# A change to a kernel

A Trainium2 kernel in raw Bass. Each change is traced through the code before it is run; then its result is given, and at the end why.

## The inputs

The reference program's inputs, by name, type and shape:

~~~text
x: float32 [6250, 256]
src: int32 [100000]
dst: int32 [100000]
L0_gnn_W1: float32 [6, 256, 256]
L0_gnn_b1: float32 [6, 256]
L0_gnn_g1: float32 [6, 256]
L0_gnn_be1: float32 [6, 256]
L0_gnn_W2: float32 [6, 256, 256]
L0_gnn_b2: float32 [6, 256]
L0_gnn_g2: float32 [6, 256]
L0_gnn_be2: float32 [6, 256]
L0_mix_kln_weight: float32 [8, 1, 32]
L0_mix_kln_bias: float32 [8, 1, 32]
L0_mix_vln_weight: float32 [8, 1, 32]
L0_mix_vln_bias: float32 [8, 1, 32]
L0_ffn_Wr: float32 [256, 8]
L0_ffn_br: float32 [8]
L0_ffn_W1: float32 [8, 256, 256]
L0_ffn_b1: float32 [8, 256]
L0_ffn_g1: float32 [8, 256]
L0_ffn_be1: float32 [8, 256]
L0_ffn_m1: float32 [8, 256]
L0_ffn_v1: float32 [8, 256]
L0_ffn_W2: float32 [8, 256, 256]
L0_ffn_b2: float32 [8, 256]
L0_ffn_g2: float32 [8, 256]
L0_ffn_be2: float32 [8, 256]
L0_ffn_m2: float32 [8, 256]
L0_ffn_v2: float32 [8, 256]
L0_ffn_Wo: float32 [8, 256, 256]
L0_ffn_bo: float32 [8, 256]
~~~

## The kernel

This version passes the check below. Parts that the changes do not touch are left out, as marked.

~~~python
import concourse.bass as bass
from concourse import mybir
from contextlib import ExitStack
P = 128
LANES = 16
def gps_layer(nc, N, E, x, src, dst, dst_next, base, gnn_w1, gnn_w2, gnn_par, mix_par, ffn_w, ffn_par, ffn_wr, ffn_br,
              ffn_bo, out):
    fp32, i32 = mybir.dt.float32, mybir.dt.int32
    bf16, i16, u8, f32r = mybir.dt.bfloat16, mybir.dt.int16, mybir.dt.uint8, mybir.dt.float32r
    ALU, ACT, AX = mybir.AluOpType, mybir.ActivationFunctionType, mybir.AxisListType
    D = gnn_w1.shape[3]
    FB = D // P
# ... lines 13 to 16 left out
    NT = (N + P - 1) // P
    NP = NT * P
    CT = 7
    NC = NT // CT
# ... lines 21 to 23 left out
    TA, TB = 4, 3
    NA, NB = TA * P, TB * P
    PAD = NP - N
    EJ = 4
    ET = src.shape[1]
    S = NC
# ... lines 30 to 36 stand in the diff
    NG = ET // GJ
    G0, G1 = ST // GJ, GS // GJ
    N1 = S * G1
    GPS = len(QS)
    NGR = S * GPS
    BJ = 2
    BW = 24
    BU = AT // BJ
    NBLD = S * BU
    BR = 3
    HB = [(0, 17), (17, 33), (33, 49)]
    BC = len(HB)
# ... lines 49 to 54 stand in the diff
    REAL = (E + P - 1) // P
    EPS_LN, EPS_BN, EPS_STD, EPS_FFN = 1e-5, 1e-5, 1e-5, 1e-3
    assert NC * CT == NT and S * ST == ET and TA + TB == CT and GS % GJ == 0 and ST % GJ == 0 and AT % BJ == 0
    assert PAD < HN and HN <= 512 and N - (NT - 1) * P > 0 and UW <= 512 and HB[-1][1] == NT
    assert all((b - a) * BW <= 512 for a, b in HB) and W1G > NDG and W1G + 2 * NC - 4 >= (S - 1) * G1 + QS[1] + 2
    assert all((b - a) * GJ <= 12 for a, b in zip(QS, QS[1:] + [G1]))
    y_table = nc.dram_tensor("y_table", (NP, D), fp32).ap()
    adjacency = nc.dram_tensor("adjacency", (S, NC, P, CT * UW), u8).ap()
    xn_cols = nc.dram_tensor("xn_cols", (P, FB, NP), fp32).ap()
    x_t = x.rearrange("(t p) f -> p t f", p=P)
    y_t = y_table.rearrange("(t p) f -> p t f", p=P)
    ds = bass.ds
    ctx = ExitStack()
    with ctx:
        def sb(name, shape, dt=fp32):
            return ctx.enter_context(nc.sbuf_tensor(name, shape, dt))
# ... lines 71 to 80 stand in the diff
        BIG = sb("BIG", [P, BIG_BYTES // 4])
        def at(start, size, dt=fp32):
            assert start + size <= BIG_BYTES
            a = BIG[:, start // 4:(start + size) // 4]
            return a if dt == fp32 else a.bitcast(dt)
        def f32r_at(name, shape, address):
            return nc.alloc_sbuf_tensor_at(name, shape, f32r, offset=address)
# ... lines 88 to 98 stand in the diff
        place = [0]
        def temp(n, dt=fp32, width=4):
            start, place[0] = place[0], place[0] + n * width
            return at(start, n * width, dt)
        dst_i, brow_i, dnx_i = (temp(ET, i32) for _ in range(3))
        dst_f, outside, brow_f, dnx_f, bad = (temp(ET) for _ in range(5))
        shi_i, slo_i = (temp(DT, i32) for _ in range(2))
        shi_f, rp, low_, fits = (temp(DT) for _ in range(4))
        gb_f, gmin_f, sb_f = temp(NG), temp(NG), temp(S)
        off_f, off_bad = temp(NBLD), temp(NBLD)
        xin = [temp(CT * D).rearrange("p (t f) -> p t f", f=D)]
        assert place[0] <= X_BYTES
        place[0] = YC_AT
        wide = temp(BR * BJ * NT * BW, bf16, 2).rearrange("p (i j n) -> p i j n", i=BR, j=BJ)
        assert place[0] <= YC_AT + YC_BYTES
        place[0] = YC_AT + YC_BYTES
        srcoh = temp(BR * BJ * P, bf16, 2).rearrange("p (i j n) -> p i j n", i=BR, j=BJ)
        key, slo = temp(DT), temp(DT)
        assert place[0] <= AC_AT
        place[0] = AC_AT
        xn2 = [temp(CT * D).rearrange("p (t f) -> p t f", f=D) for _ in range(2)]
        assert place[0] <= LD_AT
        place[0] = LD_AT
        xin.append(temp(CT * D).rearrange("p (t f) -> p t f", f=D))
# ... lines 123 to 135 stand in the diff
        h1T = G[:, 0:FB * CN].rearrange("p (b n) -> p b n", b=FB)
        h2T = G[:, FB * CN + X * D:2 * FB * CN + X * D].rearrange("p (b n) -> p b n", b=FB)
        bo_b = G[:, FB * CN:FB * CN + X * D].rearrange("p (e f) -> p e f", e=X)
        xn = G[:, 6144 - CT * D:6144].rearrange("p (t f) -> p t f", f=D)
        mixin = [G[:, i * FB * CN:(i + 1) * FB * CN].rearrange("p (b n) -> p b n", b=FB) for i in range(2)]
        mrow = G[:, 0:4 * D].rearrange("p (k f) -> p k f", k=4)
        mxc = [G[:, (4 + i) * D:(5 + i) * D] for i in range(2)]
        msq, msum, mvec = (G[:, (6 + i) * D:(7 + i) * D] for i in range(3))
        rel = sb("rel", [P, ET])
# ... lines 145 to 147 left out
        sb_i = sb("sb_i", [P, S], i32)
        off_i = sb("off_i", [P, NBLD], i32)
        step_i = sb("step_i", [P, NBLD], i32)
        idx = sb("idx", [P, ET], i32)
# ... lines 152 to 172 left out
        iota = sb("iota", [P, P])
        wstart_i = sb("wstart_i", [P, NT], i32)
        wstart = sb("wstart", [P, NT])
# ... lines 176 to 191 left out
        wmx = sb("wmx", [P, 3, NT])
        wgt = sb("wgt", [P, NT, X])
        bank = [ctx.enter_context(nc.psum_tensor(f"bank{i}", [P, 512], fp32)) for i in range(8)]
        s_const, s_w1, s_w2, s_wf = (sem(f"s_{n}") for n in ("const", "w1", "w2", "wf"))
        s_x = [sem(f"s_xc{c}") for c in range(NC)]
        s_bo, s_xt, s_mp, s_lix, s_out = (sem(f"s_{n}") for n in ("bo", "xt", "mp", "lix", "out"))
        s_xs = [sem(f"s_xs{i}") for i in range(2)]
# ... lines 199 to 204 stand in the diff
        s_stray = [sem(f"s_stray{i}") for i in range(EJ)]
        s_held = sem("s_held")
        s_pool, s_poolv, s_viol, s_prep, s_flag, s_fp, s_fpsq = (
            sem(f"s_{n}") for n in ("pool", "poolv", "viol", "prep", "flag", "fp", "fpsq"))
        s_ln, s_lnsq, s_xn, s_tr, s_zx, s_zero = (sem(f"s_{n}") for n in ("ln", "lnsq", "xn", "tr", "zx", "zero"))
        s_h, s_y, s_rcA, s_rcD = (sem(f"s_{n}") for n in ("h", "y", "rcA", "rcD"))
        s_oh, s_gh, s_gl, s_mmq, s_ev, s_gt, s_add = (sem(f"s_{n}") for n in ("oh", "gh", "gl", "mmq", "ev", "gt", "add"))
        s_sh, s_sl, s_ac, s_dn, s_dad = (sem(f"s_{n}") for n in ("sh", "sl", "ac", "dn", "dad"))
        s_am, s_doh, s_dmm, s_aev = (sem(f"s_{n}") for n in ("am", "doh", "dmm", "aev"))
        s_lr, s_loh, s_lmm, s_lev, s_ltr, s_ladd = (sem(f"s_{n}") for n in ("lr", "loh", "lmm", "lev", "ltr", "ladd"))
        s_mv, s_msq, s_kv, s_kvadd, s_ms, s_msum, s_mf, s_mm = (
            sem(f"s_{n}") for n in ("mv", "msq", "kv", "kvadd", "ms", "msum", "mf", "mm"))
        s_par, s_z1, s_z1e, s_bst, s_bn, s_bnsq, s_bnr, s_a1, s_z2, s_z2e = (
            sem(f"s_{n}") for n in ("par", "z1", "z1e", "bst", "bn", "bnsq", "bnr", "a1", "z2", "z2e"))
        s_h6, s_ftr, s_x2, s_logit, s_lgd, s_wv, s_wexp, s_fh, s_fe, s_fo, s_fb, s_fa = (
            sem(f"s_{n}") for n in ("h6", "ftr", "x2", "logit", "lgd", "wv", "wexp", "fh", "fe", "fo", "fb", "fa"))
        block = ctx.enter_context(nc.Block())
        def hold(eng, s, value):
            eng.wait_ge(s, value)
            eng.sem_inc(s_held, 1)
# ... lines 225 to 233 left out
        SLOT_USES = [(N1 - q + RQ - 1) // RQ for q in range(RQ)]
        LAND_USES = [(NBLK - k + NL - 1) // NL for k in range(NL)]
        def first_layer(l):
            return isinstance(l, int) and l == 0
        def tile_of(n):
            return n // G1 * ST + n % G1 * GJ
        GROUPS = [(u * G1 + a, u * G1 + b - 1) for u in range(S) for a, b in zip(QS, QS[1:] + [G1])]
        GROUP_OF = [g for g, (a, b) in enumerate(GROUPS) for _ in range(a, b + 1)]
        def ends_group(n):
            return GROUP_OF[n] if 0 <= n < N1 and GROUPS[GROUP_OF[n]][1] == n else None
        CHUNKS = [4, 5, 6, 0, 1, 2, 3]
        def row_buffer(pos):
            return CHUNKS[pos % NRB] % NRB
        def stored(l, c):
            return ((l - 1) * len(range(c % NRB, NC, NRB)) + c // NRB + 1) * LANES
        def loaded(l, pos):
            i = row_buffer(pos)
            first = [p for p in range(NC) if row_buffer(p) == i]
            if first_layer(l):
# ... lines 253 to 260 stand in the diff
            if first_layer(l):
                return range(0)
            m = 2 * NBLK - PRE
            return range(PRE + min(n, NDG) * m // NDG, PRE + min(n + 1, NDG) * m // NDG)
        def builds_at(n):
            return range(min(n, N1 - 1) * NBLD // (N1 - 1), min(n + 1, N1 - 1) * NBLD // (N1 - 1))
        def w1_at(l, n):
            x_ = n - W1G
            return x_ if not first_layer(l) and 0 <= x_ < HALVES - 2 else None
        def pair_tiles(m):
            return 2 if m < YP - 1 else CT - 2 * (YP - 1)
        def group_bank(g):
            return bank[4 + g % 2]
        def build_bank(B, c):
            return bank[((0, 1, 6), (2, 3, 7))[B % 2][c]]
        def half_cols(c, h):
            return c * CN + h * HN, c * CN + (h + 1) * HN
        def z1_bank(h, fo):
            return bank[2 * h + fo]
        @block.sync
        def _(sp):
# ... lines 282 to 284 left out
            loads = [(dst_i, dst), (dnx_i, dst_next),
                     (brow_i[:, 0:REAL], dst[0:1, 0:REAL].rearrange("a t -> (a t)").partition_broadcast(P)),
                     (idx[:, :], src),
# ... lines 288 to 292 left out
            assert len(loads) == N_CONST
# ... lines 294 to 297 left out
            def store_rows(l, c):
                hold(sp, s_rcA, (l - 1) * NC + c + 1)
                hold(sp, s_rcD, ((l - 1) * NC + c + 1) * (YP - 1))
                sp.dma_start(y_t[:, c * CT:(c + 1) * CT, :], Rb[c % NRB]).then_inc(s_yd[c % NRB], LANES)
# ... lines 302 to 310 left out
            def load_block(l, k):
# ... lines 312 to 315 left out
                sp.dma_start(Land[k % NL].rearrange("p t w -> p (t w)"), adjacency[k % S, CHUNKS[k // S]]
                             ).then_inc(s_ap[k % NL], LANES)
# ... lines 318 to 322 left out
            def stray_indices(l):
# ... lines 324 to 326 left out
                with sp.If(strays):
                    with sp.Fori(0, LG) as g:
                        sp.wait_ge(s_ladd, 1 + (l * LG + g) * NT)
# ... lines 330 to 344 left out
            sp.wait_ge(s_fl[1], S // 2 * LANES)
# ... lines 346 to 349 left out
            sp.wait_ge(s_fl[0], (S + 1) // 2 * LANES)
            load_block(0, NL - 1)
            sp.wait_ge(s_mmq, N1)
# ... lines 353 to 369 left out
            sp.wait_ge(s_mmq, L * N1)
            sp.wait_ge(s_dn, L * 2 * NBLK)
# ... lines 372 to 388 left out
            t0 = (NC - 1) * CT
            sp.dma_start(out[t0 * P:(NT - 1) * P, :].rearrange("(t p) f -> p t f", p=P),
                         Xrow[:, t0:NT - 1, :]).then_inc(s_out, LANES)
            sp.dma_start(out[(NT - 1) * P:N, :], Xrow[0:P - PAD, NT - 1, :]).then_inc(s_out, LANES)
            sp.wait_ge(s_out, (NC + 1) * LANES)
        @block.gpsimd
        def _(pool):
# ... lines 396 to 400 left out
            nc.gpsimd.iota(iota_i[:, :], [[1, P]], base=0, channel_multiplier=0).then_inc(s_pool, 1)
            nc.gpsimd.iota(wstart_i[:, :], [[P, NT]], base=0, channel_multiplier=0).then_inc(s_pool, 1)
            nc.gpsimd.iota(gmin_i[:, :], [[CN, S], [0, G0]], base=0, channel_multiplier=0).then_inc(s_pool, 1)
            nc.gpsimd.iota(iota16, [[1, NT * BW]], base=0, channel_multiplier=0).then_inc(s_pool, 1)
# ... lines 405 to 414 left out
                pool.wait_ge(s_pool, 11 + side)
            def mix_sums():
                for r in range(NT):
                    hold(pool, s_mv, (r + 1) * N_MV)
                    if r > 0:
# ... lines 420 to 436 stand in the diff
                strays = pool.value_load(flag[0:1, 0:1], min_val=0, max_val=ET * P)
                with pool.If(strays):
                    with pool.Fori(0, LG) as g:
                        pool.wait_ge(s_ladd, 1 + (l * LG + g) * NT)
# ... lines 441 to 447 stand in the diff
                if first_layer(l):
                    for i in range(2):
                        hold(pool, s_xs[i], (NC + 1 - i) // 2 * LANES)
                    hold(pool, s_const, N_CONST * LANES)
                else:
                    for c in range(NC - NRB, NC):
                        hold(pool, s_yd[c % NRB], stored(l, c))
                general_pass(l)
                for n in range(N1):
# ... lines 457 to 463 left out
        def _(pe):
            mm, tr = nc.tensor.matmul, nc.tensor.transpose
            def transposes(q, rows, free):
                for k in range(CT):
# ... lines 468 to 473 left out
                    for b in range(FB):
                        last = tr(bank[(4 if k < TA else 6) + b][:, i * P:(i + 1) * P],
                                  rows[:, k, b * P:(b + 1) * P], ident[:, :])
                    if k in (TA - 1, CT - 1):
                        last.then_inc(s_tr, 1)
            def rows_of_h(l):
                for c in range(NC):
                    pe.wait_ge(s_h, (l - 1) * NC + c + 1)
                    for m in range(YP):
                        if c > 0 and m == 0:
                            pe.wait_ge(s_rcA, (l - 1) * NC + c)
                        elif c > 0:
                            pe.wait_ge(s_rcD, ((l - 1) * NC + c - 1) * (YP - 1) + m)
                        for i in range(pair_tiles(m)):
                            t = c * CT + 2 * m + i
                            for b in range(FB):
                                last = tr(bank[m][:, i * D + b * P:i * D + (b + 1) * P],
                                          Zt[:, b, t * P:(t + 1) * P], ident[:, :])
                        last.then_inc(s_y, 1)
            def quad(l, n):
                g, q = GROUP_OF[n], n % 2
                first, last_ = (n == e for e in GROUPS[g])
# ... lines 496 to 513 stand in the diff
                for b in range(FB):
                    last = tr(group_bank(g)[:, b * P:(b + 1) * P], grow[:, g % 2, b * P:(b + 1) * P], ident[:, :])
                last.then_inc(s_gt, 1)
            def general_pass(l):
                strays = pe.value_load(flag[0:1, 0:1], min_val=0, max_val=ET * P)
                with pe.If(strays):
                    with pe.Fori(0, LG) as g:
                        for j in range(EJ):
                            hold(pe, s_stray[j], (l * LG + g + 1) * LANES)
                        with pe.Fori(0, NT) as w:
# ... lines 524 to 530 stand in the diff
                            for b in range(FB):
                                last = tr(bank[7][:, b * P:(b + 1) * P], grow[:, 0, b * P:(b + 1) * P], ident[:, :])
                            last.then_inc(s_ltr, 1)
                    hold(pe, s_ladd, 1 + (l + 1) * LG * NT)
            def build_adjacency(B):
                u, q, i = B // BU, B % BU, B % BR
                d = pe.value_load(step_i[0:1, B:B + 1], min_val=0, max_val=BW - 1) if q else None
                for c, (h0, h1) in enumerate(HB):
# ... lines 539 to 541 left out
                    for j in range(BJ):
                        if c == 0:
                            pe.wait_ge(s_doh, B * 2 * BJ + 2 * (j + 1))
                        last = mm(dest, srcoh[:, i, j, :], wide[:, i, j, h0 * BW:h1 * BW],
                                  start=(j == 0), stop=(j == BJ - 1))
                        if q and j == 0:
                            k = (B - 1) % BR
                            mm(dest.rearrange("p (h w) -> p h w", w=BW)[:, :, 0], srcoh[:, k, BJ - 1, :],
# ... lines 550 to 552 left out
            def mix_products(r):
# ... lines 554 to 556 left out
                for b in range(FB):
                    last = mm(bank[7][:, D + b * P:D + (b + 1) * P], mxc[r % 2][:, b * P:(b + 1) * P],
                              mxc[r % 2][:, b * P:(b + 1) * P], start=True, stop=True)
                last.then_inc(s_kv, 1)
            def mix_totals():
                pe.wait_ge(s_msum, NT)
                pe.wait_ge(s_kvadd, NT)
                pe.wait_ge(s_mp, LANES)
                mm(bank[7][:, 0:D], ones[:, :], msum, start=True, stop=True)
                for b in range(FB):
                    f = slice(b * P, (b + 1) * P)
                    mm(bank[7][:, D + b:D + b + 1], msum[:, f], ones[:, 0:1], start=True, stop=True)
                    for k in range(2):
                        last = mm(bank[7][:, D + (k + 1) * FB + b:D + (k + 1) * FB + b + 1], mrow[:, k, f],
                                  ident[:, 0:1], start=True, stop=True)
                last.then_inc(s_mf, 1)
            def dense_half(l, x_):
                k, h = x_ // 2, x_ % 2
                pos = k // S
                if h == 0:
                    if k % S == 0:
                        pe.wait_ge(s_sl, l * NC + pos + 1)
                    if k >= 2:
                        pe.wait_ge(s_dad, (l * NBLK + k - 1) * FB)
                pe.wait_ge(s_ac, l * 2 * NBLK + x_ + 1)
                for i in range(CA) if h == 0 else range(CA, CT):
# ... lines 583 to 589 stand in the diff
                n0, n1 = half_cols(c, h)
                if h == 0:
                    pe.wait_ge(s_add, l * NGR + ((c + 1) * GPS + 1 if c < NC - 1 else NGR))
                if x_ == 0:
                    pe.wait_ge(s_dad, (l + 1) * NBLK * FB)
                    hold(pe, s_w1, (l + 1) * LANES)
                if x_ >= 2:
                    pe.wait_ge(s_z1e, l * HALVES + x_ - 1)
                for fo in range(FB):
                    for b in range(FB):
                        last = mm(z1_bank(h, fo)[:, 0:HN], W1[:, b, fo * P:(fo + 1) * P], Zt[:, b, n0:n1],
                                  start=(b == 0), stop=(b == FB - 1))
                    last.then_inc(s_z1, 1)
            def gather_stage(l):
# ... lines 604 to 606 left out
                for n in range(N1):
                    quad(l, n)
                    if first_layer(l):
# ... lines 610 to 618 left out
                if first_layer(l):
                    for k in range(NBLK):
# ... lines 621 to 624 left out
                    mix_products(NBLK - 1)
                    mix_totals()
                for x_ in range(0 if first_layer(l) else HALVES - 2, HALVES):
                    w1_half(l, x_)
            def w2_stage(l):
                hold(pe, s_w2, (l + 1) * LANES)
# ... lines 631 to 651 left out
            mm(bank[7][:, 0:2], ones[:, :], n_bad[:, :], start=True, stop=True).then_inc(s_viol, 1)
            pe.wait_ge(s_prep, N_PREP)
            mm(bank[7][:, 0:1], ones[:, :], n_out[:, :], start=True, stop=True).then_inc(s_prep, 1)
# ... lines 655 to 730 left out
        def _(act):
# ... lines 732 to 736 left out
            def evict_transposed(q, c, free):
                for a, (n, off, b0) in enumerate(((NA, 0, 4), (NB, NA, 6))):
                    act.wait_ge(s_tr, q * 2 + a + 1)
                    free(a)
                    for b in range(FB):
                        last = nc.scalar.copy(Zt[:, b, c * CN + off:c * CN + off + n], bank[b0 + b][:, 0:n])
# ... lines 743 to 749 left out
            def rows_of_h(l):
                affine(0, ACT.Relu, s_h)
                for c in range(NC):
                    if c >= NRB:
                        act.wait_ge(s_yd[c % NRB], stored(l, c - NRB))
                    act.wait_ge(s_y, ((l - 1) * NC + c) * YP + 1)
                    nc.scalar.copy(Rb[c % NRB][:, 0:2, :], bank[0][:, 0:2 * D].rearrange("p (t f) -> p t f", f=D)
# ... lines 757 to 759 left out
            def high_terms(l, pos):
                if pos >= 2:
                    act.wait_ge(s_dn, l * 2 * NBLK + (pos - 1) * 2 * S)
                if first_layer(l) or pos >= NRB:
                    act.wait_ge(s_rl[row_buffer(pos)], loaded(l, pos))
                else:
                    act.wait_ge(s_rcA, (l - 1) * NC + CHUNKS[pos] + 1)
# ... lines 767 to 784 stand in the diff
                act.wait_ge(s_z1, (l * HALVES + x_ + 1) * FB)
                for fo in range(FB):
                    last = nc.scalar.copy(Zt[:, fo, n0:n1], z1_bank(h, fo)[:, 0:HN])
                last.then_inc(s_z1e, 1)
            def bn_sqrt(n):
                act.wait_ge(s_bn, n * N_BN + FB + 1)
                af(bsd[:, :], bve[:, :], ACT.Sqrt).then_inc(s_bnsq, 1)
            def w2_stage(l):
                def evict(c):
                    for h in range(2):
                        n0, n1 = half_cols(c, h)
                        act.wait_ge(s_z2, (l * HALVES + 2 * c + h + 1) * FB)
                        for fo in range(FB):
                            last = nc.scalar.copy(Zt[:, fo, n0:n1], bank[2 * h + fo][:, 0:HN])
# ... lines 799 to 811 left out
            def clear_block(u):
                if u >= 2:
                    act.wait_ge(s_fl[u % 2], u // 2 * LANES)
                nc.scalar.copy(Aclear[u % 2], zero[:, 0:1].broadcast_to([P, NT * UW // 4])).then_inc(s_am, 1)
            def move_adjacency(B):
                u, q = B // BU, B % BU
                off = act.value_load(off_i[0:1, B:B + 1], min_val=0, max_val=UW - BW)
                if q == 0:
                    act.wait_ge(s_am, u + 1)
                for c, (h0, h1) in enumerate(HB):
# ... lines 822 to 824 left out
                    nc.scalar.copy(Abuf[u % 2][:, h0:h1, ds(off, BW)], build_bank(B, c)[:, 0:(h1 - h0) * BW].rearrange(
                        "p (h w) -> p h w", w=BW)).then_inc(s_aev, 1)
            def store_block(u):
                act.wait_ge(s_aev, (u + 1) * BU * BC)
                act.dma_start(adjacency[u].rearrange("c p w -> p c w"),
                              Abuf[u % 2].rearrange("p (c t) w -> p c (t w)", c=NC)).then_inc(s_fl[u % 2], LANES)
# ... lines 831 to 894 left out
            with act.Fori(0, NC) as c:
                for e in range(X):
                    for second, buf in enumerate((h1T, h2T)):
                        for h in range(2):
                            for fo in range(FB):
                                act.wait_ge(s_fh, (c * X + e) * 8 + 4 * second + 2 * h + fo + 1)
                                af(buf[:, fo, h * HN:(h + 1) * HN], bank[2 * h + fo][:, 0:HN], ACT.Relu,
# ... lines 902 to 904 left out
        def _(dve):
            V = nc.vector
            tt, tsc, stt = V.tensor_tensor, V.tensor_scalar, V.scalar_tensor_tensor
            dve.sem_inc(s_ladd, 1)
            dve.sem_inc(s_fa, 2)
            def steps(s, start, total):
                n = [0]
                def step(ins):
                    n[0] += 1
                    assert n[0] <= total
                    ins.then_inc(s, 1)
                    hold(dve, s, start + n[0])
                return step
            def layer_norm(q, rows, dest, free):
                for k in range(CT):
                    V.bn_stats(lst[:, k, :], rows(k)).then_inc(s_ln, 1)
                for k in range(CT):
                    hold(dve, s_ln, q * N_LN + k + 1)
                    V.bn_aggr(lmv[:, k, :], lst[:, k, :]).then_inc(s_ln, 1)
                dve.wait_ge(s_ln, q * N_LN + 2 * CT)
                tsc(lve[:, :], lmv[:, :, 1], EPS_LN, None, ALU.add).then_inc(s_ln, 1)
# ... lines 926 to 929 left out
                for k in range(CT):
                    tsc(dest[:, k, :], rows(k), lmv[:, k, 0:1], lrs[:, k:k + 1], ALU.subtract,
                        ALU.mult).then_inc(s_xn, 1)
            def copy_rows(l, c):
                if c >= NRB:
                    dve.wait_ge(s_yd[c % NRB], stored(l, c - NRB))
                for m in range(1, YP):
                    n = pair_tiles(m)
                    dve.wait_ge(s_y, ((l - 1) * NC + c) * YP + m + 1)
                    V.tensor_copy(Rb[c % NRB][:, 2 * m:2 * m + n, :], bank[m][:, 0:n * D].rearrange(
                        "p (t f) -> p t f", f=D)).then_inc(s_rcD, 1)
            def low_terms(l, pos):
                dve.wait_ge(s_sh, l * NC + pos + 1)
                tt(Ych[pos % 2][:, :, 1, :], Rb[row_buffer(pos)], Ych[pos % 2][:, :, 0, :].bitcast(fp32),
# ... lines 944 to 958 stand in the diff
                    dve.wait_ge(s_dmm, (B - BR + 2) * BC)
                for j in range(BJ):
                    t = B * BJ + j
                    tsc(srcoh[:, i, j, :], iota16[:, 0:P], slo[:, t:t + 1], None, ALU.is_equal).then_inc(s_doh, 1)
                    tsc(wide[:, i, j, :], iota16[:, :], key[:, t:t + 1], None, ALU.is_equal).then_inc(s_doh, 1)
            def mix_tile(r):
                step = steps(s_mv, r * N_MV, N_MV)
                hv = lambda a: a.rearrange("p (h c) -> p h c", c=HC)
                hb = lambda a: a.unsqueeze(2).broadcast_to([P, HEADS, HC])
# ... lines 968 to 971 left out
                step(tsc(mh[:, 0, :], mh[:, 0, :], 1.0 / HC, None, ALU.mult))
# ... lines 973 to 975 left out
                step(tt(hv(x_), hv(xm), hb(mh[:, 0, :]), ALU.subtract))
                step(tt(msq, x_, x_, ALU.mult))
                step(V.tensor_reduce(mh[:, 1, :], hv(msq), AX.X, ALU.add))
                dve.wait_ge(s_msq, r + 1)
                step(tsc(mh[:, 3, :], mh[:, 2, :], EPS_STD, None, ALU.add))
                step(V.reciprocal(mh[:, 0, :], mh[:, 3, :]))
                step(tt(hv(x_), hv(x_), hb(mh[:, 0, :]), ALU.mult))
            def mix_matrix():
# ... lines 984 to 987 left out
                step(V.tensor_copy(mcol[:, :, :], bank[7][:, D:D + 3 * FB].rearrange("p (k b) -> p k b", b=FB)))
                step(tt(mvec, wv, bank[7][:, 0:D], ALU.mult))
                step(stt(mvec, bv, float(N), mvec, ALU.mult, ALU.add))
                for b in range(FB):
                    m, f = kvacc[:, b, :], slice(b * P, (b + 1) * P)
                    step(tt(m, m, wv[:, f], ALU.mult))
                    step(stt(m, bv[:, f], mcol[:, 0, b:b + 1], m, ALU.mult, ALU.add))
                    step(tsc(m, m, mcol[:, 1, b:b + 1], None, ALU.mult))
                    step(stt(m, mvec[:, f], mcol[:, 2, b:b + 1], m, ALU.mult, ALU.add))
                    step(tt(m, m, headmask[:, :], ALU.mult))
                for b in range(FB):
                    last = tt(kvacc[:, b, :], kvacc[:, b, :], ident[:, :], ALU.add)
                last.then_inc(s_mm, 1)
            def add_mix_products(r):
# ... lines 1002 to 1004 left out
                tt(kvacc[:, :, :], kvacc[:, :, :],
                   bank[7][:, D:2 * D].rearrange("p (b w) -> p b w", b=FB), ALU.add).then_inc(s_kvadd, 1)
            def group_rows(l, g):
                dve.wait_ge(s_mmq, l * N1 + GROUPS[g][1] + 1)
                if g >= 2:
                    dve.wait_ge(s_gt, l * NGR + g - 1)
                if first_layer(l):
                    V.tensor_copy(grow[:, g % 2, :], group_bank(g)[:, 0:D]).then_inc(s_ev, 1)
# ... lines 1013 to 1015 left out
            def add_group(l, g, dense):
# ... lines 1017 to 1021 left out
                if not first_layer(l):
                    dve.wait_ge(s_dad, l * NBLK * FB + dense)
# ... lines 1024 to 1026 left out
            def add_dense(l, k, groups):
                u = k % S
                first = dve.value_load(sb_i[0:1, u:u + 1], min_val=0, max_val=N - 1)
                dve.wait_ge(s_dn, l * 2 * NBLK + 2 * k + 2)
                if groups or not first_layer(l):
                    dve.wait_ge(s_add, l * NGR + groups)
                for b in range(FB):
                    if not (first_layer(l) and k == 0 and b == 0):
                        dve.wait_ge(s_dad, (l * NBLK + k) * FB + b)
                    win = Zt[:, b, ds(first, UW)]
                    tt(win, win, bank[2 * (k % 2) + b][:, 0:UW], ALU.add).then_inc(s_dad, 1)
# ... lines 1038 to 1044 left out
            def general_pass(l):
                strays = dve.value_load(flag[0:1, 0:1], min_val=0, max_val=ET * P)
                with dve.If(strays):
                    with dve.Fori(0, LG) as g:
                        with dve.Fori(0, NT) as w:
                            n = (l * LG + g) * NT + w
# ... lines 1051 to 1053 left out
                            V.tensor_tensor(onehotL, iota[:, :].unsqueeze(1).broadcast_to([P, EJ, P]),
                                            relL[:, :].unsqueeze(2).broadcast_to([P, EJ, P]),
                                            ALU.is_equal).then_inc(s_loh, 1)
                            dve.wait_ge(s_lmm, n + 1)
                            V.tensor_copy(grow[:, 0, :], bank[7][:, 0:D]).then_inc(s_lev, 1)
# ... lines 1059 to 1061 left out
                            tt(win, win, bank[7][:, 0:D].rearrange("p (b w) -> p b w", b=FB),
                               ALU.add).then_inc(s_ladd, 1)
                            dve.wait_ge(s_ladd, 1 + n + 1)
            def gather_stage(l):
                dense = [0]
                def after_half(x_, groups):
                    if x_ % 2:
                        add_dense(l, x_ // 2, groups)
                        dense[0] += FB
                        if x_ // 2 % S == 2 and x_ // 2 // S + 1 < NC:
                            low_terms(l, x_ // 2 // S + 1)
                if not first_layer(l):
                    low_terms(l, 0)
                general_pass(l)
# ... lines 1076 to 1087 stand in the diff
                        group_rows(l, ends_group(n - 1))
                    for x_ in halves_at(l, n - 1) if n > 0 else ():
                        after_half(x_, added)
                    if ends_group(n - 2) is not None:
                        add_group(l, ends_group(n - 2), dense[0])
# ... lines 1093 to 1098 left out
                if first_layer(l):
                    V.memset(msum, 0.0).then_inc(s_ms, 1)
                    low_terms(l, 0)
                    for k in range(NBLK):
# ... lines 1103 to 1106 left out
                    add_mix_products(NBLK - 1)
                    mix_matrix()
                for x_ in range(0 if first_layer(l) else HALVES - 2, HALVES):
                    z1_stats(l, x_)
            def bn_coefficients(n, o):
                hold(dve, s_bst, (n + 1) * FB * HALVES)
# ... lines 1113 to 1115 left out
                step(tsc(bve[:, :], bmv[:, :, 1], EPS_BN, None, ALU.add))
                step(tt(bmu[:, :], bmv[:, :, 0], parl[:, o, :], ALU.add))
                step(tt(bmu[:, :], parl[:, o, :], bmu[:, :], ALU.subtract))
                dve.wait_ge(s_bnsq, n + 1)
                step(V.reciprocal(brs[:, :], bsd[:, :]))
                step(tt(bsc[:, :], brs[:, :], parl[:, o + 1, :], ALU.mult))
                step(tt(bsh[:, :], bmu[:, :], bsc[:, :], ALU.mult))
                tt(bsh[:, :], bsh[:, :], parl[:, o + 2, :], ALU.add).then_inc(s_bnr, 1)
# ... lines 1124 to 1136 left out
            V.tensor_copy(iota[:, :], iota_i[:, :]).then_inc(s_poolv, 1)
# ... lines 1138 to 1214 left out
            V.tensor_copy(flag[:, :], bank[7][:, 0:1]).then_inc(s_flag, 1)
            for i in range(2):
                tsc(fsc[:, i, :, :], fpar[:, 5 * i + 4, :, :], EPS_FFN, None, ALU.add).then_inc(s_fp, 1)
# ... lines 1218 to 1224 left out
            for i in range(2):
                tt(fsh[:, i, :, :], fsh[:, i, :, :], fpar[:, 5 * i + 2, :, :], ALU.add).then_inc(s_fp, 1)
# ... lines 1227 to 1243 left out
            def rows_x2(c):
                dve.wait_ge(s_x[c], 2 * LANES)
                for k in range(CT):
                    T = c * CT + k
                    dve.wait_ge(s_ftr, T + 1)
                    tt(Xrow[:, T, :], Xrow[:, T, :], bank[T % 4][:, 0:D], ALU.add).then_inc(s_x2, 1)
# ... lines 1250 to 1255 left out
            def take_logits(c):
                dve.wait_ge(s_logit, c + 1)
                tt(wgt[:, c * CT:(c + 1) * CT, :], bank[7][:, NB:NB + CT * X].rearrange("p (t e) -> p t e", e=X),
                   br[:, :].unsqueeze(1).broadcast_to([P, CT, X]), ALU.add).then_inc(s_lgd, 1)
# ... lines 1260 to 1279 left out
            with dve.Fori(0, NC) as c:
                row = lambda k: Xrow[:, ds(c * CT + k, 1), :].rearrange("p t f -> p (t f)")
                for e in range(X):
# ... lines 1283 to 1287 left out
                    for k in range(CT):
                        dve.wait_ge(s_fb, S_ * CT + k + 1)
                        dve.wait_ge(s_fo, S_ * CT + k + 1)
                        stt(row(k), bank[4 + k % 4][:, 0:D], w(k), row(k), ALU.mult, ALU.add).then_inc(s_fa, 1)
def kernel(**inputs):
# ... lines 1293 to 1296 left out
    N, D = a["x"].shape
# ... lines 1298 to 1301 left out
    NP = -(-N // P) * P
    TILES = 16
    ET = -(-E // (P * TILES)) * TILES
# ... lines 1305 to 1343 left out
~~~

## The check

Each version is built for the chip and then run in the instruction-level simulator with its race detector on. The run must end, and the outputs must be finite and agree with the reference within bounds. A version can fail by a data race, a semaphore race, a deadlock, NaN or inf, wrong values, a read of memory that it has not written, or a refusal by the build. The simulator fills memory that was never written with NaN and refuses most reads of bytes that still belong to an earlier tile. The race detector takes semaphore waits and drains, with what follows from them, as order. Queue order serves between TensorE's matmuls and transposes, except in the row-tile case below; on another engine it does not order a compute instruction's write after an earlier compute instruction's read, whatever the distance. It also counts as data races, when nothing orders them, two engines on one PSUM bank and 32-partition quadrant, reads included; two matmuls from different row tiles of one tiling mode into one bank and quadrant; and two Pool instructions in which different Q7 cores both read or both write the same 16 partitions, the cores being counted from each operand's start partition. A wait on an engine's compute instruction covers its earlier compute instructions. Most reads of SBUF or PSUM bytes last written under another tensor's name are refused, padding included.

## Change 1, to the kernel above

~~~diff
--- before.py
+++ after.py
@@ -30,7 +30,7 @@
     ST = ET // S
     GJ = 4
     QS = [0, 3, 6, 9, 11]
-    RQ = 4
+    RQ, RQ0 = 4, 4
     AT = 60
     GS = ST - AT
     UW = 512
@@ -49,6 +49,7 @@
     DT = S * AT
     NBLK = NC * S
     CA = 4
+    NAC = 3
     NL = 3
     PRE, NDG, W1G = 6, 74, 75
     LG = ET // EJ
@@ -71,10 +72,10 @@
         def sem(name):
             return ctx.enter_context(nc.semaphore(name))
         X_BYTES, W_BYTES = NT * D * 4, 3 * X * FB * D * 4
-        YC_BYTES, AC_BYTES, LD_BYTES = CT * 2 * D * 4, CT * UW * 4, CT * UW
+        YC_BYTES, AC_BYTES, LD_BYTES = CT * 2 * D * 4, CA * UW * 4, CT * UW
         YC_AT = X_BYTES
         AC_AT = YC_AT + 2 * YC_BYTES
-        LD_AT = AC_AT + AC_BYTES
+        LD_AT = AC_AT + (NAC - 1) * AC_BYTES
         BIG_BYTES = LD_AT + NL * LD_BYTES
         assert BIG_BYTES >= X_BYTES + W_BYTES and 2 * NT * UW <= X_BYTES
         BIG_AT = (nc.sbuf_base + 31) // 32 * 32
@@ -88,11 +89,13 @@
         Xrow = at(0, X_BYTES).rearrange("p (t f) -> p t f", f=D)
         We = at(X_BYTES, W_BYTES).rearrange("p (k e b f) -> p k e b f", k=3, e=X, b=FB)
         Ych = [f32r_at(f"Ych{i}", [P, CT, 2, D], BIG_AT + YC_AT + i * YC_BYTES) for i in range(2)]
-        Ac = f32r_at("Ac", [P, CT, UW], BIG_AT + AC_AT)
+        QUAD_BYTES = GJ * 2 * D * 4
+        Ac = [f32r_at(f"Ac{i}", [P, CA, UW], BIG_AT + a)
+              for i, a in enumerate((AC_AT, AC_AT + AC_BYTES, 2 * QUAD_BYTES))]
         Land = [at(LD_AT + k * LD_BYTES, LD_BYTES, u8).rearrange("p (t w) -> p t w", w=UW) for k in range(NL)]
-        RAW_BYTES, RB_BYTES, NRB = RQ * GJ * D * 4, CT * D * 4, 3
+        RB_BYTES, NRB = CT * D * 4, 3
         RB_AT = X_BYTES - NRB * RB_BYTES
-        assert RAW_BYTES <= RB_AT and NT * UW <= RB_AT
+        assert 2 * QUAD_BYTES + AC_BYTES <= RB_AT and NT * UW <= RB_AT and len(Ac) == NAC
         Rb = [at(RB_AT + i * RB_BYTES, RB_BYTES).rearrange("p (t f) -> p t f", f=D) for i in range(NRB)]
         Aclear = [at(i * NT * UW, NT * UW) for i in range(2)]
         Abuf = [at(i * NT * UW, NT * UW, u8).rearrange("p (h w) -> p h w", w=UW) for i in range(2)]
@@ -123,13 +126,14 @@
         iota16 = temp(NT * BW, i16, 2)
         Z = sb("Z", [P, FB * (NP + UW)])
         Zt = Z[:, :].rearrange("p (b n) -> p b n", b=FB)
-        GS_BYTES = 2 * GJ * 2 * D * 4
+        GS_BYTES = 2 * QUAD_BYTES
         G_AT = (nc.sbuf_base + 31) // 32 * 32
         G = sb("G", [P, (GS_BYTES + 2 * D * 4 + 3 * GJ * P * 4) // 4])
-        Gsp = f32r_at("Gsp", [P, 2, GJ, 2, D], G_AT)
-        raw0, raw1 = (a.rearrange("p (q j f) -> p q j f", j=GJ, f=D) for a in (
-            G[:, 0:RAW_BYTES // 4], at(0, RAW_BYTES)))
-        assert RAW_BYTES <= GS_BYTES
+        places = [G[:, 0:GS_BYTES // 4], at(0, GS_BYTES)]
+        Gsp = [f32r_at(f"Gsp{q}", [P, GJ, 2, D], (G_AT, BIG_AT)[q // 2] + q % 2 * QUAD_BYTES) for q in range(RQ)]
+        raw = [places[q // 2].rearrange("p (q j k f) -> p q j k f", q=2, j=GJ, k=2)[:, q % 2, :, 1, :] for q in range(RQ)]
+        raw0 = [G[:, q * GJ * D:(q + 1) * GJ * D].rearrange("p (j f) -> p j f", j=GJ) for q in range(RQ0)]
+        assert RQ0 * GJ * D * 4 <= GS_BYTES and RQ == 4
         grow = G[:, GS_BYTES // 4:GS_BYTES // 4 + 2 * D].rearrange("p (i f) -> p i f", i=2)
         onehot = f32r_at("onehot", [P, 2, GJ, P], G_AT + GS_BYTES + 2 * D * 4)
         onehotL = G[:, GS_BYTES // 4 + 2 * D + 2 * GJ * P:].rearrange("p (j n) -> p j n", j=GJ)
@@ -199,6 +203,7 @@
         s_mixin = [sem(f"s_mixin{i}") for i in range(2)]
         s_yd = [sem(f"s_yd{i}") for i in range(NRB)]
         s_rl = [sem(f"s_rl{i}") for i in range(NRB)]
+        s_g0 = [sem(f"s_g0{q}") for q in range(RQ0)]
         s_g = [sem(f"s_g{q}") for q in range(RQ)]
         s_fl = [sem(f"s_fl{i}") for i in range(2)]
         s_ap = [sem(f"s_ap{k}") for k in range(NL)]
@@ -253,8 +258,11 @@
                 return (first.index(pos) + 1) * LANES
             later = [p for p in first if p >= NRB]
             return (len(first) + (l - 1) * len(later) + later.index(pos) + 1) * LANES
-        def raw(l):
-            return raw0 if first_layer(l) else raw1
+        def gathered(l, n):
+            if first_layer(l):
+                return raw0[n % RQ0], s_g0[n % RQ0], (n // RQ0 + 1) * GJ * LANES
+            q = n % RQ
+            return raw[q], s_g[q], ((l - 1) * SLOT_USES[q] + n // RQ + 1) * GJ * LANES
         def halves_before(l):
             return range(0, 0 if first_layer(l) else PRE)
         def halves_at(l, n):
@@ -420,17 +428,15 @@
                         hold(pool, s_msum, r)
                     nc.gpsimd.tensor_tensor(msum, msum, mxc[r % 2], ALU.add).then_inc(s_msum, 1)
             def gather(l, n):
-                q = n % RQ
-                if n >= RQ:
-                    if first_layer(l):
-                        hold(pool, s_mmq, n - RQ + 1)
-                    else:
-                        hold(pool, s_gl, (l - 1) * N1 + n - RQ + 1)
+                rows, s_rows, _ = gathered(l, n)
+                turn = RQ0 if first_layer(l) else RQ
+                if n >= turn:
+                    hold(pool, s_mmq, l * N1 + n - turn + 1)
                 for j in range(GJ):
                     t = tile_of(n) + j
                     nc.gpsimd.indirect_dma_start(
-                        out=raw(l)[:, q, j, :], out_offset=None, in_=y_table,
-                        in_offset=bass.IndirectOffsetOnAxis(ap=idx[:, t:t + 1], axis=0)).then_inc(s_g[q], LANES)
+                        out=rows[:, j, :], out_offset=None, in_=y_table,
+                        in_offset=bass.IndirectOffsetOnAxis(ap=idx[:, t:t + 1], axis=0)).then_inc(s_rows, LANES)
             def general_pass(l):
                 if first_layer(l):
                     pool.wait_ge(s_flag, 1)
@@ -441,7 +447,7 @@
                         hold(pool, s_lix, (l * LG + g + 1) * LANES)
                         for j in range(EJ):
                             nc.gpsimd.indirect_dma_start(
-                                out=raw(l)[:, 0, j, :], out_offset=None, in_=y_table,
+                                out=gathered(l, 0)[0][:, j, :], out_offset=None, in_=y_table,
                                 in_offset=bass.IndirectOffsetOnAxis(ap=idxL[:, j:j + 1], axis=0)).then_inc(s_stray[j], LANES)
                     hold(pool, s_ladd, 1 + (l + 1) * LG * NT)
             def gather_stage(l):
@@ -496,18 +502,19 @@
                 pe.wait_ge(s_oh, l * N1 + n + 1)
                 if first and g >= 2:
                     pe.wait_ge(s_add, l * NGR + g - 1)
+                rows, s_rows, there = gathered(l, n)
                 if first_layer(l):
-                    pe.wait_ge(s_g[n % RQ], (n // RQ + 1) * GJ * LANES)
+                    pe.wait_ge(s_rows, there)
                 else:
                     pe.wait_ge(s_gl, (l - 1) * N1 + n + 1)
                 for j in range(GJ):
                     start, stop = first and j == 0, last_ and j == GJ - 1
                     if first_layer(l):
-                        last = mm(group_bank(g)[:, 0:D], onehot[:, q, j, :].bitcast(fp32), raw(l)[:, n % RQ, j, :],
+                        last = mm(group_bank(g)[:, 0:D], onehot[:, q, j, :].bitcast(fp32), rows[:, j, :],
                                   start=start, stop=stop)
                     else:
                         last = mm(group_bank(g)[:, 0:2 * D], onehot[:, q, j, :],
-                                  Gsp[:, q, j, :, :].rearrange("p k f -> p (k f)"), start=start, stop=stop)
+                                  Gsp[n % RQ][:, j, :, :].rearrange("p k f -> p (k f)"), start=start, stop=stop)
                 last.then_inc(s_mmq, 1)
             def group_columns(l, g):
                 pe.wait_ge(s_ev, l * NGR + g + 1)
@@ -524,7 +531,7 @@
                             n = (l * LG + g) * NT + w
                             pe.wait_ge(s_loh, n + 1)
                             for j in range(EJ):
-                                last = mm(bank[7][:, 0:D], onehotL[:, j, :], raw(l)[:, 0, j, :],
+                                last = mm(bank[7][:, 0:D], onehotL[:, j, :], gathered(l, 0)[0][:, j, :],
                                           start=(j == 0), stop=(j == EJ - 1))
                             last.then_inc(s_lmm, 1)
                             pe.wait_ge(s_lev, n + 1)
@@ -583,7 +590,7 @@
                     for s in range(2):
                         for b in range(FB):
                             last = mm(bank[2 * (k % 2) + b][:, 0:UW], Ych[pos % 2][:, i, s, b * P:(b + 1) * P],
-                                      Ac[:, i, :], start=(i == 0 and s == 0), stop=(i == CT - 1 and s == 1))
+                                      Ac[x_ % NAC][:, i - CA * h, :], start=(i == 0 and s == 0), stop=(i == CT - 1 and s == 1))
                 last.then_inc(s_dn, 1)
             def w1_half(l, x_):
                 c, h = x_ // 2, x_ % 2
@@ -767,18 +774,19 @@
                     act.wait_ge(s_rcD, ((l - 1) * NC + CHUNKS[pos] + 1) * (YP - 1))
                 nc.scalar.copy(Ych[pos % 2][:, :, 0, :], Rb[row_buffer(pos)]).then_inc(s_sh, 1)
             def quad_high(l, n):
-                act.wait_ge(s_g[n % RQ], (l * SLOT_USES[n % RQ] + n // RQ + 1) * GJ * LANES)
-                if n >= 2:
-                    act.wait_ge(s_mmq, l * N1 + n - 1)
-                nc.scalar.copy(Gsp[:, n % 2, :, 0, :], raw(l)[:, n % RQ, :, :]).then_inc(s_gh, 1)
+                rows, s_rows, there = gathered(l, n)
+                act.wait_ge(s_rows, there)
+                if n >= RQ:
+                    act.wait_ge(s_mmq, l * N1 + n - RQ + 1)
+                nc.scalar.copy(Gsp[n % RQ][:, :, 0, :], rows).then_inc(s_gh, 1)
             def cast_half(l, x_):
                 k, h = x_ // 2, x_ % 2
                 if h == 0:
                     act.wait_ge(s_ap[k % NL], (l * LAND_USES[k % NL] + k // NL + 1) * LANES)
-                if k > 0:
-                    act.wait_ge(s_dn, l * 2 * NBLK + x_ - 1)
+                if x_ >= NAC:
+                    act.wait_ge(s_dn, l * 2 * NBLK + x_ - NAC + 1)
                 t0, t1 = (0, CA) if h == 0 else (CA, CT)
-                nc.scalar.copy(Ac[:, t0:t1, :], Land[k % NL][:, t0:t1, :]).then_inc(s_ac, 1)
+                nc.scalar.copy(Ac[x_ % NAC][:, 0:t1 - t0, :], Land[k % NL][:, t0:t1, :]).then_inc(s_ac, 1)
             def evict_z1(l, x_):
                 c, h = x_ // 2, x_ % 2
                 n0, n1 = half_cols(c, h)
@@ -944,15 +952,15 @@
                    ALU.subtract).then_inc(s_sl, 1)
             def quad_low(l, n):
                 dve.wait_ge(s_gh, (l - 1) * N1 + n + 1)
-                tt(Gsp[:, n % 2, :, 1, :], raw(l)[:, n % RQ, :, :], Gsp[:, n % 2, :, 0, :].bitcast(fp32),
+                tt(Gsp[n % RQ][:, :, 1, :], gathered(l, n)[0], Gsp[n % RQ][:, :, 0, :].bitcast(fp32),
                    ALU.subtract).then_inc(s_gl, 1)
             def one_hots(l, n):
                 t = tile_of(n)
                 if n >= 2:
                     dve.wait_ge(s_mmq, l * N1 + n - 1)
-                V.tensor_tensor(onehot[:, n % 2, :, :], iota[:, :].unsqueeze(1).broadcast_to([P, GJ, P]),
-                                rel[:, t:t + GJ].unsqueeze(2).broadcast_to([P, GJ, P]),
-                                ALU.is_equal).then_inc(s_oh, 1)
+                for j in range(GJ):
+                    last = tsc(onehot[:, n % 2, j, :], iota[:, :], rel[:, t + j:t + j + 1], None, ALU.is_equal)
+                last.then_inc(s_oh, 1)
             def build_one_hots(B):
                 i = B % BR
                 if B >= BR:
@@ -1076,12 +1084,14 @@
                 for x_ in halves_before(l):
                     after_half(x_, 0)
                 added = 0
+                if not first_layer(l):
+                    quad_low(l, 0)
                 for n in range(N1):
                     if first_layer(l):
                         for B in builds_at(n):
                             build_one_hots(B)
-                    else:
-                        quad_low(l, n)
+                    elif n + 1 < N1:
+                        quad_low(l, n + 1)
                     if n + 1 < N1:
                         one_hots(l, n + 1)
                     if ends_group(n - 1) is not None:
~~~

### Trace

1. The diff, hunk by hunk.
- Constants: `RQ, RQ0 = 4, 4` and `NAC = 3`.
- Layout: `AC_BYTES` uses `CA`, and `LD_AT` moves.
- `Ac` becomes three tensors, the third inside BIG below `RB_AT`.
- `Gsp` becomes four tensors (two in G, two in BIG). `raw` becomes their k=1 halves, and `raw0` stays dense in G.
- Semaphores `s_g0` are added, and `gathered` replaces `raw(l)`.
- Pool: `gather` waits on `s_mmq` in all layers, and the stray gathers use slot 0.
- PE: `quad`, `general_pass` and `dense_half` take the new operands.
- ACT: `quad_high` and `cast_half` have deeper rings.
- DVE: `quad_low` works in place and one quad earlier; `one_hots` becomes four `tsc`.

2. Sizes. D=256, FB=2, NT=49, CT=7, NC=S=7, G1=13, N1=91 and NBLK=49. X_BYTES is 50176, so YC_AT is 50176. AC_AT is 50176+28672=78848. AC_BYTES is 4·512·4=8192, LD_AT is 95232 and BIG_BYTES is 105984, against 103936 before. The growth is 2048 bytes, and the total cannot be formed from the printed lines. `xn2` needs 14336 of the 16384 bytes before LD_AT. RB_AT is 50176-21504=28672. The third `Ac` spans 16384..24576, so both new asserts hold.

3. Views. QUAD_BYTES is 4·2·256·4=8192. `places[...]` holds 4096 floats; with q=2, j=4, k=2 the inferred f is 256. `raw[2]` is BIG floats 0..2047 at k=1, the same bytes as `Gsp[2][:, :, 1, :]`. `raw0` takes 16384 bytes, equal to GS_BYTES. The moving operand `Gsp[n % RQ][:, j, :, :]` is 512 contiguous elements, and its output is one 2 KiB bank.

4. Names. The gather writes under G or BIG; `quad_high` and `quad_low` read `raw` under that same name. `quad_low` then writes the bytes under Gsp, where PE reads them. The high half is written and read under Gsp. The next gather rewrites the low half under G or BIG. No read crosses a name. Is the in-place subtract safe? Input and output elements coincide exactly, with no shifted overlap, so each element is replaced by its own result.

5. Gather ring, layer 1. For n=0..3 the pool waits only for `s_yd`. At n=4 it waits for 91+1, meaning quad 0 has finished; at n=90 for 91+87, quad 86. `quad_high` at n=4 waits for the same 92. Slot counts are 23, 23, 23, 22. Slot 0 in layer 1 asks 64 at n=0 and 23·64 at n=88; layer 2 starts at (23+1)·64. `s_g` counts only layers above 0 and `s_g0` only layer 0, so the formulas agree with the increments.

6. The gather now lands in G earlier than ACT used to write there. Can layer 0's `mrow`, `msum` or `mvec` still be in use? Their readers lie in or before `mix_matrix`, and DVE's z1 and BN work follows it. `s_bnr`, `s_h`, `s_y`, `s_rcA` and `s_rcD`, then the `s_yd` store, follow these before the pool's hold. That chain closes it, and the same chain covers Gsp reads of the preceding layer.

7. Cast ring. x_=0,1,2 have no `s_dn` wait. x_=3 waits for 1 (half 0 read), x_=50 for 48 and x_=97 for 95, always the reader of the same slot. Half 0 fills entries 0..3 and half 1 entries 0..2; PE indexes `i - CA * h`, giving 0..3 and 0..2. At a layer's start the z1 eviction and BN chain orders the earlier reads.

8. Who else uses bytes 16384..24576? In layer 0, `Abuf[0]` covers 0..25088. Block u=6 is its last user, and `store_block(6)` reads it by DMA with `s_fl[0]`. Can `cast_half(0, 2)` write `Ac[2]` while that DMA reads? Its printed wait is `s_ap[1]`. SP prints a wait for `s_fl[1]` at 48, hidden lines, a wait for `s_fl[0]` at 64, then `load_block(0, NL - 1)`. Blocks 0 and 1 may load before the `s_fl[0]` wait, so `s_ap[1]` alone need not close the hazard.

9. Another route is through mixing. Mix inputs that overlay raw0 in G would plausibly follow `sp.wait_ge(s_mmq, N1)`, which stands after the `s_fl[0]` wait. DVE's mix tile 0 may need such inputs, and ACT answers through `s_msq`. If ACT casts halves 0 and 1, takes the square root of tile 0 and then casts half 2, the store is ordered before the write. ACT's layer 0 loop is left out, so this stays an open risk without a demonstrated failure.

10. The third `Ac` and `Gsp[2..3]` later meet Xrow. SP waits `s_mmq` L·91 and `s_dn` L·98 before the hidden final loads; these cover the PE readers.

11. Can moving `quad_low(n+1)` ahead form a cycle? At DVE trip 0 it needs `quad_high(1)`, whose gather needs no quad. At trip 40 it needs gather 41, which needs quad 37. At trip 89 the last call needs quad 86; trip 90 makes none. If ACT casts the halves of trip n first, the last half x+1 needs dense half x-2. With x even, that in turn needs additions only up to half x-5. DVE has finished the halves of trip n-2, at least through x-3. The size-2 group is tight: a group's first quad e+3 needs the addition done at trip e+2, which precedes trip e+3. No cycle appears.

12. `one_hots`: four `tsc` take a [P,1] fp32 pointer scalar, legal on VectorE, and fill four disjoint [P,128] planes. The last increments `s_oh`, whose wait covers the earlier three. The wait for n-1 frees the parity slot. At n=90 the columns end with the quad's fourth tile.

13. `general_pass` uses slot 0 under the G name for both DMA and PE, and `s_ladd` is held before ordinary gathers begin. Four added semaphores leave a count below the 256 on the core, of which some are reserved.

14. The rings, counts, names and queue orders agree. The riskiest new access is the first write of `Ac[2]` over `Abuf[0]`; the closing line would be `sp.wait_ge(s_fl[0], (S + 1) // 2 * LANES)` through the mix inputs, partly on unseen lines. With no printed failure, the forecast is a pass with a data race as the main alternative.

Verdict before the run: it passes the check (chance of passing: 64 in 100).

### Result

The version failed with a data race.

~~~text
RaceCondition: Single-core race (core 0)
WRITE(Ac2_53) without proper synchronization with prior op READ(BIG) that updates s_fl0 to 64, but this WRITE only waited on s_fl0 >= 48. The prior op is SDMA packets on HWDGE queue of Activation (qActDynamicHW) engines 0,1,2,3,4,5,6,7,8,9,10,11,12,13,14,15 (#13 on engine 0).
Prior Instruction I-25197 : ACT DMACopy wait:S[s_aev]>=630 out=[dt.uint8@adjacency_set+19267584:[[3584, 128], [458752, 7], [1, 3584]]] in=[dt.uint8@BIG_set:[[105984, 128], [3584, 7], [1, 3584]]] queue=qActDynamicHW mode=Copy oob_is_err=True cce_op=AluOpType.bypass single_packet=False ant_dge_precooked=True  update:S[s_fl0]+=16
Current Instruction I-25208 : ACT TensorCopy wait:S[s_ap1]>=16 out=[dt.float32r@Ac2_53_set:[[2048, 128], [1, 2048]]] in=[dt.uint8@BIG_set+98816:[[105984, 128], [1, 2048]]]  update:S[s_ac]++1
~~~

## Trying a fix

Step 8 found this: the write I-25208 is `cast_half(0, 2)` into `Ac[2]`, guarded by `s_ap[1]` at 16. The read I-25197 is `store_block(6)`, which raises `s_fl[0]` to 64; the write is ordered only after 48. The new third address needs that last count.

~~~diff
--- before.py
+++ after.py
@@ -784,4 +784,6 @@
                 if h == 0:
                     act.wait_ge(s_ap[k % NL], (l * LAND_USES[k % NL] + k // NL + 1) * LANES)
+                if first_layer(l) and x_ == NAC - 1:
+                    act.wait_ge(s_fl[0], (S + 1) // 2 * LANES)
                 if x_ >= NAC:
                     act.wait_ge(s_dn, l * 2 * NBLK + x_ - NAC + 1)
~~~

Blocks 0, 2, 4 and 6 raise `s_fl[0]` to 64, so the first write of `Ac[2]` now follows every store from `Abuf[0]`. Later writes of that slot follow the wait. The store is issued earlier in the same ACT stream, so the wait adds no cycle, and no space changes. The remaining risk is a second race at the layer boundaries or in the left-out loops, which the first fault may have hidden. Chance of passing: 82 in 100.

The patched version passed the check.

The run confirms that the wait for 64 ends the reported race, and no second fault showed; the patched version was not run on a chip. The patch cures the fault. It gives up the overlap of block 6's store with the first cast into `Ac[2]` and with the ACT work behind that cast. ACT's loop is left out, so the claim that the store is issued earlier rests on the instruction numbers. The SP wait could instead stand before block 1's load, which would hold that load back too.

## Why change 1 failed

The Trainium skill's DMA page says that only the full 16 means a DMA has finished, so issuing the store from ACT does not order its reads before ACT's later cast. Before the change `Ac` lay at `AC_AT` = 78848, outside both `Abuf` tensors, and that placement protected the store.

On a chip, cast floats could reach block 6 of `adjacency`; not run.

The trace in hindsight. Step 9 went wrong. After step 8 had the exact pair, step 9 looked for cover in mix inputs that "plausibly follow" `sp.wait_ge(s_mmq, N1)` and in a square root that ACT might run between halves 1 and 2. No printed line sets that order.

The printed code pointed the other way. `sp.wait_ge(s_fl[0], (S + 1) // 2 * LANES)` stands directly before `load_block(0, NL - 1)`, so it guards block 2, whose casts are halves 4 and 5. Halves 2 and 3 use block 1.

Step 14 repeats the error: it calls that SP wait the closing line, although no printed line makes ACT's half 2 depend on it. The patched version puts the wait for the same count directly before that cast. The byte sizes in step 2 and the counts in step 7 hold.

To carry over. When a ring buffer gains a slot placed over another phase's bytes, check the first write of that slot, where the ring wait is skipped, against the last use of the old bytes. Where that use is a DMA, having issued it from the same engine does not order a compute write after it; a wait chain to the DMA's full completion count does.
